# A change to a kernel

A Trainium2 kernel in Tile. Each change is traced through the code before it is run; then its result is given, and at the end why.

## The inputs

From the reference program:

~~~python
kernel_name = 'mk_adj_resnorm_d2_adj_1024_1dfe27'
def setup_inputs(seed: int = 0):
    np.random.seed(seed)
    _w = jnp.asarray
    def _rec_inputs():
        import jax
        import jax.numpy as jnp
        _gk = jax.random.key(seed)
        x = 7.22e-05 + 1 * jax.random.normal(jax.random.fold_in(_gk, 1), (2708, 1024), jnp.float32)
        _a = jax.random.bernoulli(jax.random.fold_in(_gk, 2), 0.00295421, (2708, 2708))
        _a = jnp.logical_or(_a, jnp.swapaxes(_a, -1, -2))
        _a = jnp.logical_or(_a, jnp.eye(2708, dtype=bool))
        adj = _a.astype(jnp.int32)
        return x, adj
    x, adj = _rec_inputs()
    def _L0_gnn_setup():
        import jax, jax.numpy as jnp
        import numpy as np
        N, D, O = (8192, 1024, 1024)
        key = jax.random.key(seed)
        ks = jax.random.split(key, 6)
        s = 1.0 / np.sqrt(D)
        x = jax.random.normal(ks[0], (N, D), dtype=jnp.float32)
        adj = jax.random.randint(ks[1], (N, N), 0, 2, dtype=jnp.int32)
        Wf = jax.random.normal(ks[2], (D, D), dtype=jnp.float32) * s
        Wg = jax.random.normal(ks[3], (D, D), dtype=jnp.float32) * s
        W = jax.random.normal(ks[4], (D, O), dtype=jnp.float32) * s
        bf = jnp.zeros((D,), dtype=jnp.float32)
        bg = jnp.zeros((D,), dtype=jnp.float32)
        bW = jnp.zeros((O,), dtype=jnp.float32)
        return {'x': x, 'adj': adj, 'Wf': Wf, 'bf': bf, 'Wg': Wg, 'bg': bg, 'W': W, 'bW': bW}
    _L0_gnn_all = _L0_gnn_setup()
    _L0_gnn_in = {k: v for k, v in _L0_gnn_all.items() if k in ('Wf', 'bf', 'Wg', 'bg', 'W', 'bW', )}
    del _L0_gnn_all
    def _L1_gnn_setup():
        import jax, jax.numpy as jnp
        import numpy as np
        N = 8192
        F_IN = 1024
        F_OUT = 1024
        ALPHA = 0.2
        NEG_INF = -9000000000000000.0
        key = jax.random.key(seed)
        k0, k1, k2, k3, k4 = jax.random.split(key, 5)
        input = jax.random.normal(k0, (N, F_IN), dtype=jnp.float32)
        W = jax.random.normal(k1, (F_IN, F_OUT), dtype=jnp.float32) * np.sqrt(2.0 / (F_IN + F_OUT)).astype(np.float32)
        a1 = jax.random.normal(k2, (F_OUT, 1), dtype=jnp.float32) * 0.05
        a2 = jax.random.normal(k3, (F_OUT, 1), dtype=jnp.float32) * 0.05
        adj = jax.random.randint(k4, (N, N), 0, 2, dtype=jnp.int32)
        return {'input': input, 'adj': adj, 'W': W, 'a1': a1, 'a2': a2}
    _L1_gnn_all = _L1_gnn_setup()
    _L1_gnn_in = {k: v for k, v in _L1_gnn_all.items() if k in ('W', 'a1', 'a2', )}
    del _L1_gnn_all
    return {
        "x": x,
        "adj": adj,
        "L0_gnn_Wf": _L0_gnn_in["Wf"],
        "L0_gnn_bf": _L0_gnn_in["bf"],
        "L0_gnn_Wg": _L0_gnn_in["Wg"],
        "L0_gnn_bg": _L0_gnn_in["bg"],
        "L0_gnn_W": _L0_gnn_in["W"],
        "L0_gnn_bW": _L0_gnn_in["bW"],
        "L1_gnn_W": _L1_gnn_in["W"],
        "L1_gnn_a1": _L1_gnn_in["a1"],
        "L1_gnn_a2": _L1_gnn_in["a2"],
    }
~~~

## The kernel

This version passes the check below. Parts that the changes do not touch are left out, as marked.

~~~python
from contextlib import ExitStack
import concourse.bass as bass
import concourse.tile as tile
from concourse import mybir
from concourse.masks import make_identity
from concourse._compat import with_exitstack
F32 = mybir.dt.float32
BF16 = mybir.dt.bfloat16
I32 = mybir.dt.int32
AF = mybir.ActivationFunctionType
ALU = mybir.AluOpType
AX = mybir.AxisListType
NEG = -9000000000000000.0
BIG = 3.4028234663852886e38
SLOPE = 0.2
EPS = 1e-5
def split_nodes(n):
    if n % 128 == 0:
        return [128] * (n // 128)
    nb = n // 128 + 1
    for k in range(nb):
        last = n - 128 * (nb - 1 - k) - 112 * k
        if 96 < last <= 128:
            return [128] * (nb - 1 - k) + [112] * k + [last]
    raise ValueError(n)
CAP = 40
NONE = 8192
SORTED = [10] + [7] * 4 + [6] * 13 + [5] * 30 + [4] * 28 + [3] * 9
BLOCKS = [
# ... lines 30 to 38 left out
GROUPS = [84]
# ... lines 40 to 42 left out
TILES = [SORTED[_g] for _g in GROUPS]
class InOrder:
    def __init__(self, tc, engine):
        self.tc, self.engine, self.last = tc, engine, None
    def __getattr__(self, name):
        op = getattr(self.engine, name)
        def run(*args, **kwargs):
            made = self.tc.keep_in_program_order(op(*args, **kwargs))
            if self.last is not None:
                self.tc.add_manual_dep(
                    made.ins, self.last,
                    mybir.DependencyInfo(mybir.DependencyClass.NoSync, mybir.DependencyReason.DATA),
                    reason="in order")
            self.last = made.ins.name
            return made
        return run
# ... lines 59 to 80 left out
def listed_path(ctx, tc, x, adj, Wf, bf, Wg, bg, W, bW, W1, a1, a2, out):
    nc = tc.nc
    P = 128
    N, D = x.shape
    KC = D // P
    H = D // 512
    TW = D + 4
    NB = (N + P - 1) // P
    nsize = [min(P, N - P * b) for b in range(NB)]
    NG = (N + 31) // 32
    nrows = [32] + [P] * (NB - 1)
# ... lines 92 to 94 left out
    QT = CAP // 4
    Q = 4
# ... lines 97 to 101 left out
    const = ctx.enter_context(tc.tile_pool(name="const", bufs=1))
    small = ctx.enter_context(tc.tile_pool(name="small", bufs=3))
    dram = ctx.enter_context(tc.tile_pool(name="dram", bufs=1, space=bass.MemoryType.DRAM))
    ps_t = ctx.enter_context(tc.tile_pool(name="ps_t", bufs=2, space=bass.MemoryType.PSUM))
    ps_m = ctx.enter_context(tc.tile_pool(name="ps_m", bufs=2, space=bass.MemoryType.PSUM))
    ps_s = ctx.enter_context(tc.tile_pool(name="ps_s", bufs=1, space=bass.MemoryType.PSUM))
    LD = dram.tile([N * Q, QT], I32, name="LD")
    T1 = dram.tile([N, TW], F32, name="T1")
    X1S = dram.tile([N, D], F32, name="X1S")
    ident = const.tile([P, P], F32, name="ident")
    make_identity(nc, ident)
    ones = const.tile([P, 1], F32, name="ones")
    nc.gpsimd.memset(ones, 1.0)
    ones3 = const.tile([35, P], BF16, name="ones3")
    nc.gpsimd.memset(ones3, 1.0)
    stack = const.tile([P, 32], F32, name="stack")
    rep = const.tile([P, Q, 32], F32, name="rep")
    quad = const.tile([P, Q], F32, name="quad")
# ... lines 120 to 127 left out
    SL = const.tile([P, NG, QT], I32, name="SL")
    SL0 = const.tile([P, NSL0, QT], I32, name="SL0")
    ids = const.tile([P, NB], I32, name="ids")
    nc.gpsimd.memset(ids[:, 0:1], 0)
    idq = const.tile([P, NG], I32, name="idq")
    flag = const.tile([1, 1], I32, name="flag")
    bad = const.tile([P, 4], F32, name="bad")
    f1 = const.tile([P, NB], F32, name="f1")
    nc.gpsimd.memset(f1, 0.0)
    s0 = const.tile([P, 1], F32, name="s0")
    rows3 = const.tile([35, D], BF16, name="rows3")
    c3, b3 = rows3[0:3], rows3[32:35]
    scores = [const.tile([P, Q, QT], F32, name=f"scores{i}") for i in range(2)]
    for t in scores:
        nc.gpsimd.memset(t, 0.0)
    def gather(engine, dst, table, idx, rows=N):
        return engine.indirect_dma_start(
            out=dst, out_offset=None, in_=table,
            in_offset=bass.IndirectOffsetOnAxis(ap=idx, axis=0), bounds_check=rows - 1, oob_is_err=False)
    wm = ctx.enter_context(tc.tile_pool(name="wm", bufs=1))
    M = wm.tile([P, KC, D], F32, name="M")
    rb = wm.tile([P, D], F32, name="rb")
    u1b = wm.tile([P, D], F32, name="u1b")
    u2b = wm.tile([P, D], F32, name="u2b")
    NSEG, SEG = 20, 136
    NCL = QT + 1
    with tc.tile_pool(name="pre", bufs=1) as pre:
        iota = pre.tile([P, N], F32, name="iota")
        nc.gpsimd.iota(iota, pattern=[[-1, N]], base=NONE, channel_multiplier=0,
                       allow_small_or_imprecise_dtypes=True)
        L = pre.tile([P, NB, CAP], F32, name="L")
        PL = pre.tile([P, NB, Q, QT], I32, name="PL")
        tot = pre.tile([P, NB], F32, name="tot")
        cnt = pre.tile([P, NB], F32, name="cnt")
        cls = pre.tile([P, NB], F32, name="cls")
# ... lines 163 to 165 left out
        none = pre.tile([P, 1], F32, name="none")
        nc.gpsimd.memset(none, float(NONE))
        def ramp(name, count, step, base, dtype=F32, part=0):
            t = pre.tile([P, count], dtype, name=name)
            nc.gpsimd.iota(t, pattern=[[step, count]], base=base, channel_multiplier=part,
                           allow_small_or_imprecise_dtypes=True)
            return t
# ... lines 173 to 175 left out
        highs = pre.tile([P, NG], F32, name="highs")
        rows512 = ramp("rows512", NB, 512, 0)
        part4 = ramp("part4", 1, 0, 0, part=4)
        lower = pre.tile([P, P], BF16, name="lower")
# ... lines 180 to 182 left out
        early = pre.tile([P, NB, NB], F32, name="early")
# ... lines 184 to 186 left out
        onesb = pre.tile([P, P], BF16, name="onesb")
        nc.gpsimd.memset(onesb, 1.0)
        qcol = pre.tile([P, 1], F32, name="qcol")
# ... lines 190 to 204 left out
        with tc.tile_pool(name="adjp", bufs=3) as adjp, tc.tile_pool(name="cands", bufs=2) as cands, \
                tc.tile_pool(name="wt", bufs=1) as wt, tc.tile_pool(name="stage", bufs=3) as stage:
            def row_parts(rest, dst):
                for i in range(3):
                    t = pre.tile([1, 512], BF16, name="part", bufs=2)
                    nc.gpsimd.tensor_copy(t, rest)
                    nc.gpsimd.dma_start(dst[i:i + 1], t)
                    if i < 2:
                        nxt = pre.tile([1, 512], F32, name="rest", bufs=3)
                        nc.gpsimd.tensor_tensor(nxt, rest, t, op=ALU.subtract)
                        rest = nxt
            WfT = wt.tile([P, KC, D], F32, name="WfT")
            half_tile = lambda: wt.tile([P, KC, 512], F32, name="halfT", bufs=2)
# ... lines 218 to 222 left out
            def load_weights(upto):
                while len(loaded) < min(upto, len(order)):
                    w, k = order[len(loaded)]
                    t = stage.tile([P, D], F32, name="rows")
                    act.dma_start(t, w[k * P:(k + 1) * P, :])
                    loaded.append(t)
            at = iter(range(len(order)))
            def turned(dst):
                n = next(at)
                load_weights(n + 3)
                t = loaded[n]
                for k0 in range(0, KC, 4):
                    pt = ps_t.tile([P, 4, P], F32, name="pt")
                    for i in range(4):
                        pe.transpose(pt[:, i, :], t[:, (k0 + i) * P:(k0 + i + 1) * P], ident)
                    act.copy(dst[:, k0:k0 + 4, :], pt)
            def weights():
                late = []
                def flush():
                    while late:
                        late.pop(0)()
                def m_product(k, h):
                    pm = ps_m.tile([P, H, 512], F32, name="pm")
                    for i in range(KC):
                        pe.matmul(pm[:, 0, :], WfT[:, i, k * P:(k + 1) * P], WgT[h][:, i, :],
                                  start=(i == 0), stop=(i == KC - 1))
                    late.append(lambda: act.copy(M[:, k, h * 512:(h + 1) * 512], pm[:, 0, :]))
                def c_product(h):
                    half = slice(h * 512, (h + 1) * 512)
                    pm = ps_m.tile([P, H, 512], F32, name="pm")
# ... lines 253 to 257 left out
                    def take():
                        crow = pre.tile([1, 512], F32, name="rest", bufs=3)
                        act.copy(crow, pm[0:1, 0, :])
                        act.copy(rb[64:128, half], pm[64:128, 0, :])
                        for q in range(2):
                            act.copy(rb[32 * q:32 * q + 32, half], pm[64 + 32 * q:96 + 32 * q, 0, :])
                        row_parts(crow, c3[:, half])
                    late.append(take)
                def u_product(h, wT):
                    half = slice(h * 512, (h + 1) * 512)
                    pm = ps_m.tile([P, H, 512], F32, name="pm")
# ... lines 269 to 272 left out
                    def take():
                        for j, u in enumerate((u1b, u2b)):
                            mine, other = 64 * j, 64 - 64 * j
                            act.copy(u[mine:mine + 64, half], pm[mine:mine + 64, 0, :])
                            for q in (0, 32):
                                act.copy(u[other + q:other + q + 32, half], pm[mine + q:mine + q + 32, 0, :])
                    late.append(take)
                four = pre.tile([32, P], F32, name="four")
                for i, v in enumerate((bg, bf, a1, a2)):
                    act.dma_start(four[8 * i:8 * i + 8], v.rearrange("(k p) -> k p" if i < 2 else "(k p) o -> k (p o)", p=P))
                cols = pre.tile([P, 4, KC], F32, name="cols")
# ... lines 284 to 287 left out
                pt = ps_t.tile([P, 4, P], F32, name="pt")
# ... lines 289 to 292 left out
                for k in range(KC):
# ... lines 294 to 298 left out
                    if k in (2, 5):
                        half = slice(k // 3 * 512, k // 3 * 512 + 512)
                        brow = pre.tile([1, 512], F32, name="rest", bufs=3)
# ... lines 302 to 306 left out
                t = pre.tile([P, KC], F32, name="bfbg")
                t1 = pre.tile([P, 1], F32, name="bfbg1")
                nc.vector.scalar_tensor_tensor(t, bfc, 1.0, bgc, op0=ALU.mult, op1=ALU.mult, accum_out=t1)
                pt = ps_t.tile([P, 4, P], F32, name="pt")
# ... lines 311 to 334 left out
            def lists(b):
                n = nsize[b]
                t = adjp.tile([P, N], I32, name="adj")
# ... lines 338 to 342 left out
                cand = cands.tile([P, NSEG, 8], F32, name="cand")
# ... lines 344 to 351 left out
                j2 = cands.tile([P, CAP], F32, name="j2")
                nc.vector.tensor_scalar(j2[:n], L[:n, b, :], 0.0, 0.0, op0=ALU.is_gt, op1=ALU.add,
                                        accum_out=cnt[:n, b:b + 1])
                j3 = cands.tile([P, QT], F32, name="j3")
                nc.vector.tensor_scalar(j3[:n], fours[:n], cnt[:n, b:b + 1], 0.0, op0=ALU.is_lt, op1=ALU.add,
                                        accum_out=cls[:n, b:b + 1])
            def keep_lists(b):
                n = nsize[b]
                act.activation(PL[:n, b], L[:n, b].rearrange("p (t q) -> p q t", q=Q), AF.Relu,
                                     scale=-1.0, bias=none[:n])
                act.dma_start(LD.rearrange("(n q) t -> n (q t)", q=Q)[b * P:b * P + n, :],
                                    PL[:n, b].rearrange("p q t -> p (q t)"))
# ... lines 364 to 377 left out
        eq = pre.tile([P, NB, NCL], F32, name="eq")
        gt = pre.tile([P, NB, NCL], F32, name="gt")
        nc.vector.tensor_tensor(eq, bc(cls, 2, [P, NB, NCL]), bc(classes, 1, [P, NB, NCL]), op=ALU.is_equal)
        nc.vector.tensor_tensor(gt, bc(cls, 2, [P, NB, NCL]), bc(classes, 1, [P, NB, NCL]), op=ALU.is_gt)
        sumb = pre.tile([P, 2, NCL], BF16, name="sumb")
# ... lines 383 to 385 left out
        pt = ps_t.tile([P, 4, P], F32, name="pt")
        pe.matmul(pt[:, 0, :NCL], lower, sumb[:, 0, :], start=True, stop=False)
        pe.matmul(pt[:, 0, :NCL], onesb, sumb[:, 1, :], start=False, stop=True)
        same = pre.tile([P, NB, NB], F32, name="same")
        nc.vector.tensor_tensor(same, bc(cls, 2, [P, NB, NB]), bc(cls, 1, [P, NB, NB]), op=ALU.is_equal)
        nc.vector.tensor_mul(same, same, early)
        rank = pre.tile([P, 2, NB], F32, name="rank")
# ... lines 393 to 395 left out
        ranki = pre.tile([P, NB], I32, name="ranki")
        nc.vector.tensor_add(ranki, rank[:, 0, :], rank[:, 1, :])
        hl = pre.tile([P, 2, NB], I32, name="hl")
        nc.vector.tensor_scalar(hl[:, 0, :], ranki, 5, None, op0=ALU.logical_shift_right)
        nc.vector.tensor_scalar(hl[:, 1, :], ranki, 31, None, op0=ALU.bitwise_and)
        hlf = pre.tile([P, 2, NB], F32, name="hlf")
        nc.vector.tensor_copy(hlf, hl)
        low = pre.tile([P, NB, 32], F32, name="low")
        nc.vector.tensor_tensor(low, bc(hlf[:, 1, :], 2, [P, NB, 32]), bc(lows, 1, [P, NB, 32]), op=ALU.is_equal)
        low4 = pre.tile([P, NB, 2, 32], BF16, name="low4")
        act.activation(low4[:, :, 0, :], low, AF.Copy, scale=part4)
        nc.vector.tensor_tensor(low4[:, :, 1, :], low, bc(rows512, 2, [P, NB, 32]), op=ALU.mult)
        hot = pre.tile([P, NB, NG], BF16, name="hot")
# ... lines 409 to 412 left out
        pt = ps_t.tile([P, 4, P], F32, name="pt")
# ... lines 414 to 417 left out
        at64 = pre.tile([64, NG], F32, name="at64")
        nc.vector.tensor_copy(at64, pt[:64, 0, :NG])
        pt = ps_t.tile([P, 4, P], F32, name="pt")
# ... lines 421 to 427 left out
        t = pre.tile([P, NB], F32, name="badt")
        nc.vector.scalar_tensor_tensor(t, tot, 1.0, cnt, op0=ALU.mult, op1=ALU.not_equal, accum_out=bad[:, 1:2])
        t = pre.tile([P, NB], F32, name="badu")
        nc.vector.tensor_scalar(t, cnt, 0.0, 0.0, op0=ALU.is_equal, op1=ALU.add, accum_out=bad[:, 2:3])
        t = pre.tile([P, NB], F32, name="badv")
        nc.vector.tensor_scalar(t, L[:, :, 0], float(NONE), 0.0, op0=ALU.is_gt, op1=ALU.add,
                                accum_out=bad[:, 3:4])
    def turn(rows, n, dst, halves=False):
        pts = []
        for k0 in range(0, KC, 4):
            pt = ps_t.tile([P, 4, P], F32, name="pt")
            at = slice(64, 64 + n) if halves and k0 and n < P else slice(0, n)
            for k in range(4):
                pe.transpose(pt[:, k, :n], rows[at, (k0 + k) * P:(k0 + k + 1) * P], ident[at, at])
            pts.append(pt)
        yield
        for k0, pt in zip(range(0, KC, 4), pts):
            if halves and k0 and n == P:
                for a, b in ((0, 64), (64, 0)):
                    act.copy(dst[:, k0:k0 + 4, a:a + 64], pt[:, :, b:b + 64])
            else:
                act.copy(dst[:, k0:k0 + 4, :n], pt[:, :, :n])
    def product(n, xT, w, row=None):
        pm = ps_m.tile([P, H, 512], F32, name="pm")
        for h in range(H):
            half_product(pm, h, n, xT, w, row)
        return pm
    def half_product(pm, h, n, xT, w, row=None):
        c = slice(h * 512, (h + 1) * 512)
        if row is not None:
            pe.matmul(pm[:n, h, :], ones3[row:row + 3, :n], rows3[row:row + 3, c], start=True, stop=False)
        for k in range(KC):
            pe.matmul(pm[:n, h, :], xT[:, k, :n], w[:, k, c],
                      start=(row is None and k == 0), stop=(k == KC - 1))
    def two_products(n, xT, w, row=None):
        halves = [ps_m.tile([P, H, 512], F32, name="pm") for h in range(H)]
        for h in range(H):
            half_product(halves[h], h, n, xT, w, row)
        return halves
    def split_product(xT, w, parts, row=None, pm=None):
        pm = ps_m.tile([P, H, 512], F32, name="pm") if pm is None else pm
        for h in range(H):
            c = slice(h * 512, (h + 1) * 512)
            if row is not None:
                pe.matmul(pm[:32, h, :], ones3[row:row + 3, :32], rows3[row:row + 3, c], start=True, stop=False)
            for k in range(KC // Q):
                for p in range(Q):
                    i = p * KC // Q + k
                    pe.matmul(pm[32 * p:32 * p + 32, h, :], xT[:, i, :32], w[:, i, c],
                              start=(k == 0 and (row is None or p > 0)), stop=(k + 1 == KC // Q))
        yield
        act.copy(parts, flat(pm))
        yield
        pm = ps_m.tile([P, H, 512], F32, name="pm")
        for h in range(H):
            pe.matmul(pm[:, h, :], rep, parts[:, h * 512:(h + 1) * 512], start=True, stop=True)
        return pm
    def whole(steps):
        while True:
            try:
                next(steps)
            except StopIteration as end:
                return end.value
    flat = lambda pm: pm.rearrange("p h d -> p (h d)")
    def scatter(table, idx, src):
        pool.indirect_dma_start(
            out=table, out_offset=bass.IndirectOffsetOnAxis(ap=idx, axis=0), in_=src,
            in_offset=None, bounds_check=N - 1, oob_is_err=False)
    def norm(z, n, made=None):
        st = small.tile([P, H, 6], F32, name="bst")
        mv = small.tile([P, 2], F32, name="mv")
# ... lines 499 to 503 left out
        var, r, t = (small.tile([P, 1], F32, name=s) for s in ("var", "rstd", "newton"))
# ... lines 505 to 508 left out
        for _ in range(3):
# ... lines 510 to 512 left out
        sh = small.tile([P, 1], F32, name="sh")
# ... lines 514 to 516 left out
    MOST = max(sum(TILES[g] for g in gs) for gs in groups)
# ... lines 518 to 520 left out
        units, at = [], 0
# ... lines 522 to 533 left out
    class Layer:
        def __init__(self, units, rings, width, table, stp, batched, flight=None):
            self.flight, self.issued = flight, []
            self.units, self.table, self.width, self.stp, self.batched = units, table, width, stp, batched
            self.first = {g: i for i, g in enumerate(g for u in units for g in u.gs)}
            self.slots = [(t, i) for t in rings for i in range(t.shape[1])]
            self.count = len(self.slots)
            self.order = [(u, g, t) for u in units for _, g, t in u.tiles]
            assert all(self.first[g] < NSL0 for _, g, _ in self.order[:self.count])
            self.next, self.free, self.most = 0, set(), len(self.order)
        def marks(self, tiles):
            return (4, 12, tiles) if self.batched else range(1, tiles + 1)
        def rows(self, m):
            t, k = self.slots[m % self.count]
            return t[:, k, :self.width]
        def gathers(self, latest=None):
# ... lines 550 to 556 left out
            for m in ready:
# ... lines 558 to 560 left out
                if self.flight is not None:
                    if len(self.issued) >= self.flight:
                        tc.add_manual_dep(
# ... lines 564 to 567 left out
        def soft(self, u):
            sc, shape = u.sc, [P, u.G, u.T]
            mq = small.tile([P, Q], F32, name="mq")
            dve.tensor_reduce(mq[:, :u.G], sc, AX.X, ALU.max)
            m4 = small.tile([32, Q, Q], F32, name="m4")
            for q in range(Q):
                dve.tensor_copy(m4[:, :u.G, q], mq[32 * q:32 * q + 32, :u.G])
            m1 = small.tile([32, Q], F32, name="m1")
# ... lines 576 to 580 left out
            u.st = self.stp.tile([P, MOST, 32], F32, name="st")
# ... lines 582 to 591 left out
            u.rs = small.tile([P, Q], F32, name="rs")
            dve.tensor_reduce(u.rs[:, :u.G], sc, AX.X, ALU.add)
        def sums(self, u, po, hooks, y):
            pt = ps_t.tile([P, 4, P], F32, name="pt")
            place = lambda k, h: 32 * ((k + 2 * h) % 4)
            for h in range(H):
                for k in range(u.G):
                    j = place(k, h)
                    pe.matmul(pt[j:j + 32, 0, h:h + 1], stack, u.rs[:, k:k + 1], start=True, stop=True)
            ri = small.tile([P, H], F32, name="ri")
            spans = [(slice(0, P), slice(0, H))] if u.G == 4 else \
                [(slice(j, j + 32), slice(h, h + 1)) for h in range(H) for j in (place(0, h),)]
            for rows, h in spans:
                dve.reciprocal(ri[rows, h], pt[rows, 0, h])
            index = {(k, t): m for m, (k, g, t) in enumerate(u.tiles)}
            queues = []
            for c in range(4):
                two = [(k, h) for h, k in enumerate((c, (c + 2) % 4)) if k < u.G]
                queues.append([(k, h, t) for t in range(u.T) for k, h in two if t < TILES[u.gs[k]]])
            done, halves, freed = 0, {}, []
            marks = self.marks(len(u.tiles))
            while any(queues):
                now = [q.pop(0) for q in queues if q]
                for k, h, t in now:
                    j = place(k, h)
                    pe.matmul(po[j:j + 32, h, :], u.st[:, u.col[k, t], :],
                              self.rows(u.at + index[k, t])[:, h * 512:(h + 1) * 512],
                              start=(t == 0), stop=(t == TILES[u.gs[k]] - 1))
                for k, h, t in now:
                    halves[k, t] = halves.get((k, t), 0) + 1
                    if halves[k, t] == H:
                        freed.append(u.at + index[k, t])
                        if done + 1 in marks:
                            self.free.update(freed)
                            self.gathers(freed[-1])
                            freed = []
                        for f in hooks.get(done, []):
                            f()
                        done += 1
            for k, fs in sorted(hooks.items()):
                if k >= done:
                    for f in fs:
                        f()
            for h in range(H):
                rows = slice(0, P) if u.G == 4 else slice(place(0, h), place(0, h) + 32)
                c = slice(h * 512, (h + 1) * 512)
                act.activation(y[rows, c], po[rows, h, :], AF.Copy, scale=ri[rows, h:h + 1])
    def masked(u):
        o = small.tile([P, Q, QT], F32, name="off")[:, :u.G, :u.T]
        dve.tensor_scalar(o, SL[:, u.gs[0]:u.gs[0] + u.G, :u.T], float(N), -1e30, op0=ALU.is_ge, op1=ALU.mult)
        return o
    def load_lists(b):
        for g in groups[b]:
            gather(pool, SL[:, g, :], LD[:, :], idq[:, g:g + 1], N * Q)
    def spread(v, n, name):
        qd = small.tile([P, Q], F32, name=name)
        dve.tensor_scalar(qd[:n], quad[:n], v, None, op0=ALU.mult)
        return qd
    ring = ctx.enter_context(tc.tile_pool(name="ring", bufs=1)).tile([P, R0, TW], F32, name="ring")
    with ExitStack() as s0s:
        new_pool = lambda name, bufs: s0s.enter_context(tc.tile_pool(name=name, bufs=bufs))
        Wt = new_pool("w0", 1).tile([P, KC, D], F32, name="Wt")
        tp, frp = new_pool("tp", 2), new_pool("frp", Q)
        stp, xp, yp, jp = (new_pool(n, 1) for n in ("stp0", "xp", "yp", "jp0"))
        zs = new_pool("zp", 1).tile([P, TW], F32, name="z")
        seq = [1, 0, *range(2, NB)]
        units = cut(R0, 2, seq)
        lay = Layer(units, [ring], D, x, stp, False)
        xb, q, qd, F, Fr, xTs, yTs, Wp, y, Z = ({} for _ in range(10))
        def load_x(b):
            xb[b] = xp.tile([P, D], F32, name="xb") if b > 0 else zs[:, :D]
            gather(pool, xb[b][:nrows[b]], x, ids[:nrows[b], b:b + 1])
        def dot(a, v, n, col):
            j = jp.tile([P, D], BF16, name="j")
            dve.scalar_tensor_tensor(j[:n], a, 1.0, v[:n], op0=ALU.mult, op1=ALU.mult, accum_out=col)
        def q_dot(b):
            n = nrows[b]
            qs = small.tile([P, 1], F32, name="qs")
            dot(xb[b][:n], rb, n, qs[:n])
            qd[b] = spread(qs[:n], n, "qd")
        def q_spread(b):
            n = nrows[b]
            pt = ps_t.tile([P, 4, P], F32, name="pt")
            pe.matmul(pt[:, 0, :Q], rep[:n], qd.pop(b)[:n], start=True, stop=True)
            yield
            q[b] = small.tile([P, Q], F32, name="q")
            dve.tensor_scalar(q[b], pt[:, 0, :Q], s0, None, op0=ALU.add)
        def x_turn(b):
            xTs[b] = tp.tile([P, KC, P], F32, name="xT")
            for _ in turn(xb[b], nrows[b], xTs[b]):
                pass
        def f_product(b):
            F[b] = product(nrows[b], xTs.pop(b), M, 0)
        def replicate(b, k):
            Fr[b, k] = frp.tile([P, D], F32, name="Fr")
            for p in range(Q):
                act.copy(Fr[b, k][32 * p:32 * p + 32, :], flat(F[b])[32 * k:32 * k + 32, :])
        def dots(u, lo, hi):
            for m in range(lo, hi):
                k, g, t = u.tiles[m]
                dot(lay.rows(u.at + m), Fr[u.b, k], P, u.sc[:, k, t:t + 1])
        def soft(u):
            dve.tensor_tensor(u.sc, u.sc, q[u.b][:, :u.G].unsqueeze(2).to_broadcast([P, u.G, u.T]), op=ALU.add)
            dve.scalar_tensor_tensor(u.sc, u.sc, 0.0, masked(u), op0=ALU.max, op1=ALU.add)
            lay.soft(u)
        def load_residual(b):
            t, at = lay.slots[(lay.next + b + 2 - NB) % lay.count]
            Z[b] = zs if b + 2 < NB else t[:, at, :]
            gather(pool, Z[b][:nrows[b], :D], x, ids[:nrows[b], b:b + 1])
        def close(b):
            n, m, z = nrows[b], valid[b], Z.pop(b)
            pm = Wp.pop(b)
            def add(h):
                c = slice(h * 512, (h + 1) * 512)
                dve.tensor_add(z[:n, c], pm[h][:n, h, :], z[:n, c])
            if b + 1 < NB:
                dve.tensor_add(z[:n, :D], flat(pm)[:n], z[:n, :D])
            steps = norm(z, n, None if b + 1 < NB else add)
            next(steps)
            yield
            for _ in steps:
                pass
            sp.dma_start(X1S[start[b]:start[b] + m, :], z[:m, :D])
            yield
# ... lines 716 to 721 left out
        def first_gathers(g0, g1):
            at = lay.first[g0]
            dve.tensor_scalar(SL0[:, at:at + g1 - g0], SL[:, g0:g1, :], float(N - 1), None, op0=ALU.min)
            lay.gathers()
        load_x(1)
        load_x(0)
# ... lines 728 to 730 left out
        q_dot(0)
        lay.most = len(units[0].tiles) // 2
        first_gathers(1, 5)
        x_turn(1)
        spread0, spread1 = q_spread(0), q_spread(1)
        next(spread1)
        load_x(2)
        lay.most = len(units[0].tiles)
        lay.gathers()
        load_lists(2)
        lay.most += len(units[1].tiles)
        first_gathers(0, 1)
        x_turn(0)
        halves = two_products(P, xTs.pop(1), M, 0)
        pool.memset(zs[:, D:], 0.0)
        load_lists(3)
        next(spread0)
        for steps in (spread1, spread0):
            for _ in steps:
                pass
        xTs[2] = tp.tile([P, KC, P], F32, name="xT")
        turn2 = turn(xb[2], nrows[2], xTs[2])
        next(turn2)
        small_f = split_product(xTs.pop(0), M, yp.tile([P, D], F32, name="y"), 0,
                                ps_s.tile([P, H, 512], F32, name="po"))
        next(small_f)
        for k in range(Q):
            Fr[1, k] = frp.tile([P, D], F32, name="Fr")
        for ks in ((0, 1), (2, 3)):
            for h in range(H):
                c = slice(h * 512, (h + 1) * 512)
                for k in ks:
                    for p in range(Q):
                        act.copy(Fr[1, k][32 * p:32 * p + 32, c], halves[h][32 * k:32 * k + 32, h, :])
            for _ in turn2:
                pass
        next(small_f)
        q_dot(2)
        load_x(3)
        load_lists(4)
        f_product(2)
        spread2 = q_spread(2)
        next(spread2)
        Fr[0, 0] = zs[:, :D]
        act.copy(Fr[0, 0], flat(whole(small_f)))
        act.dma_start(Wt, W.rearrange("(k p) d -> p k d", p=P))
        dots(units[0], 0, len(units[0].tiles))
        lay.most = len(lay.order)
        for g in range(5, max(g for _, g, _ in lay.order[:lay.count]) + 1, 4):
            first_gathers(g, g + 4)
        soft(units[0])
        for _ in spread2:
            pass
        closing, loaded = iter(()), 3
        for k, u in enumerate(units):
            nxt = units[k + 1] if k + 1 < len(units) else None
            b = u.b
            back = seq[k - 1] if k > 0 else None
            ahead = seq[k + 2] if k + 2 < NB else None
            first = k == 0
            po = ps_s.tile([P, H, 512], F32, name="po")
            y[b] = yp.tile([P, D], F32, name="y")
            if back is not None:
                for _ in yTs[back][1]:
                    pass
            reps = list(range(len(nxt.gs))) if nxt is not None and not first else []
            for r in reps[:1]:
                replicate(nxt.b, r)
            next(closing, None)
            if loaded is not None:
                q_dot(loaded)
                loaded = None
            next(closing, None)
            for r in reps[1:3]:
                replicate(nxt.b, r)
            if nxt is None:
                for _ in closing:
                    pass
                Wp[back] = product(P, yTs.pop(back)[0], Wt, 32)
            lay.sums(u, po, {12: [lambda s=closing: [None for _ in s]]}, y[b])
            closing = iter(())
            if ahead is not None and not first:
                x_turn(ahead)
# ... lines 814 to 816 left out
            if back is not None and nxt is not None:
                load_residual(back)
                if back > 0:
                    Wp[back] = product(P, yTs.pop(back)[0], Wt, 32)
                else:
                    Wp[back] = whole(split_product(yTs.pop(back)[0], Wt, frp.tile([P, D], F32, name="Fr"), 32))
            if k + 2 == NB:
                load_residual(b)
            spreading = iter(())
            if ahead is not None and not first:
                spreading = q_spread(ahead)
                next(spreading)
            for r in reps[3:]:
                replicate(nxt.b, r)
# ... lines 831 to 834 left out
            yT = tp.tile([P, KC, P], F32, name="xT")
            steps = turn(y[b], nrows[b], yT, halves=True)
            next(steps)
            yTs[b] = yT, steps
            if k + 2 == NB:
                for _ in steps:
                    pass
            if k + 4 < NB and not first:
                load_lists(seq[k + 4])
            if nxt is not None:
                dots(nxt, 0, len(nxt.tiles))
            for _ in spreading:
                pass
            if nxt is not None:
                soft(nxt)
            if back is not None:
                closing = close(back)
                next(closing)
        b = NB - 1
        load_residual(b)
        for _ in yTs[b][1]:
            pass
        Wp[b] = two_products(P, yTs.pop(b)[0], Wt, 32)
        for _ in closing:
            pass
        for _ in close(b):
            pass
    with ExitStack() as s1s:
        new_pool = lambda name, bufs: s1s.enter_context(tc.tile_pool(name=name, bufs=bufs))
        tp, yp, zp, ovp = (new_pool(n, 1) for n in ("tp1", "yp1", "zp1", "ovp"))
        stp = new_pool("stp1", 2)
        x1 = [rb, u1b]
        z1 = [u2b, zp.tile([P, D], F32, name="z1")]
        more = new_pool("ring1", 1).tile([P, R1 - R0, TW], F32, name="more")
        order1 = sorted(range(NB), key=lambda b: (sum(TILES[g] for g in groups[b]), b))
        units = cut(R1, Q, order1)
        lay = Layer(units, [ring, more], TW, T1[:, :], stp, True, 5)
        done1 = {b: i for i, b in enumerate(order1)}
        for u in units:
            g, at = u.gs[0], lay.first[u.gs[0]]
            if u.at < lay.count:
                dve.tensor_scalar(SL0[:, at:at + u.G], SL[:, g:g + u.G, :], float(N - 1), None, op0=ALU.min)
        fq = ovp.tile([P, NB, Q], F32, name="fq")
        f1q = ovp.tile([P, NB, Q], F32, name="f1q")
        dve.tensor_tensor(fq, f1.unsqueeze(2).to_broadcast([P, NB, Q]), quad.unsqueeze(1).to_broadcast([P, NB, Q]),
                          op=ALU.mult)
        pt = ps_t.tile([P, 4, P], F32, name="pt")
        pe.matmul(pt[:, 0, :Q * NB], rep, fq.rearrange("p b q -> p (b q)"), start=True, stop=True)
        dve.tensor_copy(f1q.rearrange("p b q -> p (b q)"), pt[:, 0, :Q * NB])
        def scores1(u):
            for k, g in enumerate(u.gs):
                at = [lay.slots[(u.at + m) % lay.count] for m, tile in enumerate(u.tiles) if tile[0] == k]
                t0 = 0
                while t0 < len(at):
                    t, s = at[t0]
                    step = at[t0 + 1][1] - s if t0 + 1 < len(at) and at[t0 + 1][0] is t else 0
                    c = 1
                    while step > 0 and t0 + c < len(at) and at[t0 + c][0] is t and at[t0 + c][1] == s + c * step:
                        c += 1
                    dve.tensor_scalar(u.sc[:, k, t0:t0 + c], t[:, s:s + (c - 1) * step + 1:max(step, 1), D],
                                      f1q[:, u.b, k:k + 1], None, op0=ALU.add)
                    t0 += c
            dve.scalar_tensor_tensor(u.sc, u.sc, SLOPE, u.sc, op0=ALU.mult, op1=ALU.max)
            dve.tensor_add(u.sc, u.sc, masked(u))
            lay.soft(u)
        def close1(b, pm):
            m, xt, z = valid[b], x1[done1[b] % 2], z1[done1[b] % 2]
            sp.dma_start(xt[:m], X1S[start[b]:start[b] + m, :])
            last = b == order1[-1]
            def add(h):
                c = slice(h * 512, (h + 1) * 512)
                dve.scalar_tensor_tensor(z[:m, c], pm[h][:m, h, :], 0.0, xt[:m, c], op0=ALU.max, op1=ALU.add)
            if not last:
                dve.scalar_tensor_tensor(z[:m], flat(pm)[:m], 0.0, xt[:m], op0=ALU.max, op1=ALU.add)
            for _ in norm(z, m, add if last else None):
                pass
            yield
            scatter(out, ids[:m, b:b + 1], z[:m])
        over = ovp.tile([P, NG, QT], F32, name="over")
        def mark_over(b):
            for g in groups[b]:
                if g == 0:
                    for q in range(Q):
                        pool.memset(over[32 * q:32 * q + valid[0], 0, TILES[0]:], 1.0)
                elif TILES[g] < QT:
                    pool.memset(over[:, g, TILES[g]:], 1.0)
        def count_over():
            dve.scalar_tensor_tensor(over, SL, float(N), over, op0=ALU.is_lt, op1=ALU.mult)
            dve.tensor_reduce(bad[:, 0:1], over, AX.XY, ALU.add)
            dve.tensor_reduce(bad[:, 0:1], bad, AX.X, ALU.add)
            pt = ps_t.tile([P, 4, P], F32, name="pt")
            pe.matmul(pt[0:1, 0, 0:1], bad[:, 0:1], ones, start=True, stop=True)
            act.copy(flag, pt[0:1, 0, 0:1])
        lay.gathers()
        pool.memset(over, 0.0)
        scores1(units[0])
        closing = iter(())
        for k, u in enumerate(units):
            b = u.b
            po = ps_s.tile([P, H, 512], F32, name="po")
            y = yp.tile([P, D], F32, name="y1")
            lay.sums(u, po, {6: [lambda s=closing: [None for _ in s]]}, y)
            yT = tp.tile([P, KC, P], F32, name="yT")
            for _ in turn(y, nrows[b], yT, halves=True):
                pass
            if k + 1 == NB:
                prod = two_products(P, yT, M)
            elif b > 0:
                prod = product(P, yT, M)
            else:
                prod = whole(split_product(yT, M, z1[1]))
# ... lines 946 to 948 left out
            if k == NB // 2 + 1:
                count_over()
            if k + 1 < NB:
                scores1(units[k + 1])
            closing = close1(b, prod)
            if k + 1 < NB:
                next(closing)
            if k + 2 == NB:
                unfit = nc.values_load(flag[0:1, 0:1])
        for _ in closing:
            pass
# ... lines 960 to 976 left out
):
    nc = tc.nc
    P = 128
    N, D = x.shape
    KC = D // P
    H = D // 512
    size = split_nodes(N)
    NB = len(size)
# ... lines 985 to 992 left out
    NG = len(groups)
    gw = [sum(size[i] for i in g) for g in groups]
    goff = [off[g[0]] for g in groups]
    const = ctx.enter_context(tc.tile_pool(name="const", bufs=1))
    small = ctx.enter_context(tc.tile_pool(name="small", bufs=2))
    dram = ctx.enter_context(tc.tile_pool(name="dram", bufs=1, space=bass.MemoryType.DRAM))
    ps_m = ctx.enter_context(tc.tile_pool(name="ps_m", bufs=2, space=bass.MemoryType.PSUM))
    ps_t = ctx.enter_context(tc.tile_pool(name="ps_t", bufs=2, space=bass.MemoryType.PSUM))
    ps_o = ctx.enter_context(tc.tile_pool(name="ps_o", bufs=2, space=bass.MemoryType.PSUM))
    fts = dram.tile([NB * P, D], F32, name="fts")
    x1s = dram.tile([N, D], F32, name="x1s")
    V = const.tile([P, NB, D], F32, name="V")
    VT = V.rearrange("p b (k n) -> p b k n", k=KC)
    G = const.tile([P, KC * N], F32, name="G")
    gT = G.rearrange("p (k n) -> p k n", k=KC)
    ident = const.tile([P, P], F32, name="ident")
    make_identity(nc, ident)
    eps = const.tile([P, 1], F32, name="eps")
    nc.vector.memset(eps, EPS)
    bft = const.tile([P, KC], F32, name="bft")
    bgt = const.tile([P, KC], F32, name="bgt")
    f1 = const.tile([P, NB], F32, name="f1")
    f2 = const.tile([P, NB], F32, name="f2")
    turn = [0]
    def evac(dst, src):
        turn[0] += 1
        if turn[0] % 2:
            nc.vector.tensor_copy(dst, src)
        else:
            nc.scalar.copy(dst, src)
    def transpose_rows(rows, n, dst):
        for k0 in range(0, KC, 4):
            pt = ps_t.tile([P, 4, P], F32, name="pt")
            for k in range(4):
                nc.tensor.transpose(pt[:, k, :n], rows[:n, (k0 + k) * P:(k0 + k + 1) * P], ident[:n, :n])
            evac(dst[:, k0:k0 + 4, :n], pt[:, :, :n])
    with tc.tile_pool(name="wring", bufs=8) as wring, tc.tile_pool(name="bwp", bufs=1) as bwp:
# ... lines 1030 to 1032 left out
        NXS = (KC * N - xs0) // D
        def load_x(i):
            xs = G[:, xs0 + (i % NXS) * D:xs0 + (i % NXS + 1) * D]
            nc.sync.dma_start(xs[:size[i]], x[off[i]:off[i] + size[i], :])
            return xs
        def x_group(g):
            rows = [load_x(i) for i in groups[g]]
            for i, r in zip(groups[g], rows):
                transpose_rows(r, size[i], VT[:, i])
        def f_group(g):
# ... lines 1043 to 1046 left out
            for o in range(KC):
                pm = ps_m.tile([P, 512], F32, name="pm")
# ... lines 1049 to 1064 left out
        bw2 = bwp.tile([H, 512], F32, name="bw2")
# ... lines 1066 to 1073 left out
        for o in range(KC):
            t = wring.tile([P, KC, P], F32, tag="w", name="wg")
# ... lines 1076 to 1078 left out
        for o in range(KC):
            for g in range(NG):
                ib, w = groups[g], size[groups[g][0]]
                nb = len(ib)
                pm = ps_m.tile([P, 512], F32, name="pm")
# ... lines 1084 to 1088 left out
            t = wring.tile([P, D], F32, tag="w", name="ww")
            nc.sync.dma_start(t, W[o * P:(o + 1) * P, :])
            ww.append(t)
        for i in range(NB):
            n = size[i]
            po = ps_o.tile([P, H, 512], F32, name="po")
            for h in range(H):
                nc.tensor.matmul(po[:n, h, :], ident[:H, h:h + 1].to_broadcast([H, n]), bw2,
                                 start=True, stop=False)
                for k in range(KC):
                    nc.tensor.matmul(po[:n, h, :], VT[:, i, k, :n], ww[k][:, h * 512:(h + 1) * 512],
                                     start=False, stop=(k == KC - 1))
            for h in range(H):
                evac(V[:n, i, h * 512:(h + 1) * 512], po[:n, h, :])
    att = ctx.enter_context(tc.tile_pool(name="att", bufs=2))
    S, NM, RS = {}, {}, {}
    def mask_chunk(i, g):
        n, s = size[i], S[i][:size[i], goff[g]:goff[g] + gw[g]]
        ad = ADJ[i, g][:n, :gw[g]]
        m = ad.bitcast(F32)
        nc.vector.tensor_scalar(m, ad, 0.0, BIG, op0=ALU.is_gt, op1=ALU.mult)
        nc.vector.scalar_tensor_tensor(s, m, NEG, s, op0=ALU.add, op1=ALU.min)
    ADJ = {}
    def load_adj(i, g):
        t = att.tile([P, 512], I32, name="adj")
        nc.sync.dma_start(t[:size[i], :gw[g]], adj[off[i]:off[i] + size[i], goff[g]:goff[g] + gw[g]])
        ADJ[i, g] = t
    def soft(i):
        n = size[i]
        NM[i] = small.tile([P, 1], F32, name="nm")
        RS[i] = small.tile([P, 1], F32, name="rs")
        nc.vector.tensor_reduce(NM[i][:n], S[i][:n], AX.X, ALU.max, negate=True)
        nc.scalar.activation(S[i][:n], S[i][:n], AF.Exp, bias=NM[i][:n], accum_out=RS[i][:n])
    def attend(i, hooks):
        n = size[i]
        po = ps_o.tile([P, H, 512], F32, name="po")
        def turn_group(q):
            pt = ps_t.tile([P, 4, P], F32, name="pt")
            for b, j in enumerate(groups[q]):
                nc.tensor.transpose(pt[:size[j], b, :n], S[i][:n, off[j]:off[j] + size[j]], ident[:n, :n])
            st = att.tile([P, 4, P], F32, name="sT")
            jn = [size[j] for j in groups[q]]
            if len(set(jn)) == 1:
                evac(st[:jn[0], :len(jn), :n], pt[:jn[0], :len(jn), :n])
            else:
                for b, m in enumerate(jn):
                    evac(st[:m, b, :n], pt[:m, b, :n])
            return st
        st = turn_group(0)
        for q in range(NG):
            nxt = turn_group(q + 1) if q + 1 < NG else None
            for b, j in enumerate(groups[q]):
                for h in range(H):
                    nc.tensor.matmul(po[:n, h, :], st[:size[j], b, :n], V[:size[j], j, h * 512:(h + 1) * 512],
                                     start=(j == 0), stop=(j == NB - 1))
            for f in hooks.get(q, []):
                f()
            st = nxt
        return po
    def finish(i, po, xt, zt, res, dst, relu):
        n = size[i]
        rows = slice(off[i], off[i] + n)
        nc.sync.dma_start(xt[:n], res[rows, :])
        ri = small.tile([P, 1], F32, name="ri")
        nc.vector.reciprocal(ri[:n], RS[i][:n])
        st = small.tile([P, H, 6], F32, name="bst")
        mv = small.tile([P, 2], F32, name="mv")
        for h in range(H):
            c = slice(h * 512, (h + 1) * 512)
            if relu:
                nc.scalar.activation(zt[:n, c], po[:n, h, :], AF.Relu, scale=ri[:n])
                nc.vector.tensor_add(zt[:n, c], zt[:n, c], xt[:n, c])
            else:
                nc.vector.scalar_tensor_tensor(zt[:n, c], po[:n, h, :], ri[:n], xt[:n, c],
                                               op0=ALU.mult, op1=ALU.add)
            nc.vector.bn_stats(st[:n, h, :], zt[:n, c])
        nc.vector.bn_aggr(mv[:n], st[:n])
        sd = small.tile([P, 1], F32, name="sd")
# ... lines 1167 to 1170 left out
    def scores0(i):
        n = size[i]
        fT = att.tile([P, KC, P], F32, name="fT", bufs=1)
        nc.sync.dma_start(fT[:, :, :n], fts[i * P:(i + 1) * P, :].rearrange("p (k n) -> p k n", k=KC)[:, :, :n])
        S[i] = att.tile([P, N], F32, name="S")
        for g in range(NG):
            load_adj(i, g)
            pm = ps_m.tile([P, 512], F32, name="pm")
# ... lines 1179 to 1184 left out
    at = KC * D
# ... lines 1186 to 1197 left out
    for i in range(NB):
        hooks = {}
        if i + 1 < NB:
            scores0(i + 1)
            hooks[1] = [lambda: soft(i + 1)]
        else:
            for k in range(KC):
# ... lines 1205 to 1207 left out
        po = attend(i, hooks)
        finish(i, po, S[i][:, D:2 * D], S[i][:, 0:D], x, x1s, False)
    def x1_block(i):
        r = rot[i % 4]
        nc.sync.dma_start(r[:size[i]], x1s[off[i]:off[i] + size[i], :])
        transpose_rows(r, size[i], xT1[i % 2])
    x1_block(0)
    for i in range(NB):
# ... lines 1216 to 1218 left out
        po = ps_o.tile([P, H, 512], F32, name="po")
# ... lines 1220 to 1228 left out
        pt = ps_t.tile([P, 4, P], F32, name="pt")
        nc.tensor.transpose(pt[:, 0, :n], f2[:n, i:i + 1].to_broadcast([n, P]), ident[:n, :n])
        evac(f2b[:, off[i]:off[i] + n], pt[:, 0, :n])
    def score1(i, g):
        n = size[i]
        if g == 0:
            S[i] = att.tile([P, N], F32, name="S")
        load_adj(i, g)
        s = S[i][:n, goff[g]:goff[g] + gw[g]]
        nc.scalar.activation(s, f2b[:n, goff[g]:goff[g] + gw[g]], AF.Identity, bias=f1[:n, i:i + 1])
        nc.vector.scalar_tensor_tensor(s, s, SLOPE, s, op0=ALU.mult, op1=ALU.max)
        mask_chunk(i, g)
# ... lines 1241 to 1249 left out
        po = attend(i, hooks)
        finish(i, po, rot[i % 2], rot[2 + i % 2], x1s, out, True)
_INS = ['x', 'adj', 'L0_gnn_Wf', 'L0_gnn_bf', 'L0_gnn_Wg', 'L0_gnn_bg', 'L0_gnn_W', 'L0_gnn_bW',
        'L1_gnn_W', 'L1_gnn_a1', 'L1_gnn_a2']
_OUTS = [((2708, 1024), 'float32')]
def kernel(**inputs):
# ... lines 1256 to 1262 left out
    for name in _INS:
        a = _np.ascontiguousarray(inputs[name])
        arrays[f"in_{name}_dram"] = a
        args.append(nc.dram_tensor(f"in_{name}_dram", a.shape, _mybir.dt.from_np(a.dtype), kind="ExternalInput").ap())
    for i, (shape, dtype) in enumerate(_OUTS):
        dt = _mybir.dt.from_np(_np.dtype(dtype))
        args.append(nc.dram_tensor(f"out_{i}_dram", shape, dt, kind="ExternalOutput").ap())
# ... lines 1270 to 1275 left out
~~~

## The check

Each version is built for the chip and then run in the instruction-level simulator with its race detector on. The run must end, and the outputs must be finite and agree with the reference within bounds. A version can fail by a data race, a semaphore race, a deadlock, NaN or inf, wrong values, a read of memory that it has not written, or a refusal by the build. The simulator fills memory that was never written with NaN and refuses most reads of bytes that still belong to an earlier tile. Tile gives a tile its slot at its first write; tiles of one tag take their slots in the order in which the code first writes them, while other ready work may be reordered; a deadlock over slots is found when the kernel is built.

## Change 1, to the kernel above

~~~diff
--- before.py
+++ after.py
@@ -861,8 +861,8 @@
             pass
     with ExitStack() as s1s:
         new_pool = lambda name, bufs: s1s.enter_context(tc.tile_pool(name=name, bufs=bufs))
-        tp, yp, zp, ovp = (new_pool(n, 1) for n in ("tp1", "yp1", "zp1", "ovp"))
-        stp = new_pool("stp1", 2)
+        yp, zp, ovp = (new_pool(n, 1) for n in ("yp1", "zp1", "ovp"))
+        stp, tp = (new_pool(n, 2) for n in ("stp1", "tp1"))
         x1 = [rb, u1b]
         z1 = [u2b, zp.tile([P, D], F32, name="z1")]
         more = new_pool("ring1", 1).tile([P, R1 - R0, TW], F32, name="more")
@@ -929,33 +929,41 @@
         pool.memset(over, 0.0)
         scores1(units[0])
         closing = iter(())
+        turned = {}
         for k, u in enumerate(units):
             b = u.b
             po = ps_s.tile([P, H, 512], F32, name="po")
             y = yp.tile([P, D], F32, name="y1")
-            lay.sums(u, po, {6: [lambda s=closing: [None for _ in s]]}, y)
+            lay.sums(u, po, {12: [lambda s=closing: [None for _ in s]]}, y)
+            closing = iter(())
+            prods = {c: product(P, turned.pop(c), M) for c in list(turned)}
             yT = tp.tile([P, KC, P], F32, name="yT")
-            for _ in turn(y, nrows[b], yT, halves=True):
-                pass
-            if k + 1 == NB:
-                prod = two_products(P, yT, M)
-            elif b > 0:
-                prod = product(P, yT, M)
+            steps = turn(y, nrows[b], yT, halves=True)
+            next(steps)
+            if b == 0:
+                for _ in steps:
+                    pass
+                prods[b] = whole(split_product(yT, M, z1[1]))
             else:
-                prod = whole(split_product(yT, M, z1[1]))
+                turned[b] = yT
             for i in (2 * k, 2 * k + 1):
                 if i < NB:
                     mark_over(i)
+            if k + 1 < NB:
+                scores1(units[k + 1])
+            for _ in steps:
+                pass
             if k == NB // 2 + 1:
                 count_over()
-            if k + 1 < NB:
-                scores1(units[k + 1])
-            closing = close1(b, prod)
-            if k + 1 < NB:
+            for c, pm in prods.items():
+                closing = close1(c, pm)
                 next(closing)
             if k + 2 == NB:
                 unfit = nc.values_load(flag[0:1, 0:1])
+        prod = two_products(P, turned.pop(b), M)
         for _ in closing:
+            pass
+        for _ in close1(b, prod):
             pass
     return unfit
 @with_exitstack
~~~

### Trace

**Step 1. The diff, hunk by hunk.**
- Hunk 1: pool "tp1" goes from `bufs=1` to `bufs=2` (tag "yT", `[P, KC, P]` F32). "yp1", "zp1", "ovp" and "stp1" keep their counts; the pool order changes.
- Hunk 2a: `turned = {}` is added and the hook key moves from 6 to 12. After `sums`, `closing = iter(())`, then `prods` holds the product of the block turned one trip earlier (tag "pm", four banks in two slots).
- Hunk 2b: `turn` is split: transposes at `next(steps)`, ACT copies after `scores1(units[k + 1])` (tag "pt", two one-bank slots). Block 0 is turned and multiplied at once.
- Hunk 2c: `count_over()` moves behind `scores1`; `close1` runs for each entry of `prods`.
- Hunk 2d: after the loop come `two_products` for the last block, the drain of `closing`, and the last `close1`.

**Step 2. Space.** One more yT slot is 8 * 128 * 4 = 4096 bytes per partition. Does it fit? `R0`, `R1`, `NSL0` and `cut` are left out, and "ring" and "more" together hold `R1` rows of 1028 * 4 = 4112 bytes, so the total cannot be formed. If `R1` was chosen to fill the memory, 4096 bytes could be too much. This stays open as a risk. PSUM does not grow: ps_t 2 banks, ps_m 4, ps_s 2, which is all 8.

**Step 3. Names.** `listed_path` already has `def turned(dst)`, which `weights()` calls. Both are the same local, so after `turned = {}` a later call from `weights` would call a dict. The weights work writes `WfT` from pool "wt" and tiles of `pre`, and both `with` blocks have closed before layer 1, so no call remains. The comprehension's `c` is its own. The loop's `for c, pm in prods.items()` rebinds an outer `c` and `pm`, but `half_product`, `split_product`, `add` and `close1` bind their own. The names are safe.

**Step 4. First trips.** `SORTED` has 1+4+13+30+28+9 = 85 entries, so `TILES[0] = SORTED[84] = 3`. Block 0 has the one group 0, sum 3. A block of four groups has at least 12, so `order1[0]` is 0.

k=0: `closing` is empty and `prods` is `{}`. `next(steps)` issues eight transposes into two pt tiles. `if b == 0` drains the copies and `split_product(yT, M, z1[1])` gives `prods[0]`. `scores1(units[1])` runs; the second drain of `steps` does nothing. `close1(0, pm)` takes index 0: `x1[0]` = rb, `z1[0]` = u2b, and stops at its `yield`.

k=1: the hook scatters block 0. `turned` is empty, so `prods` is `{}`. The block's yT enters `turned` before its copies are issued, but they are issued in the same trip by `for _ in steps`. `closing` stays empty.

k=2: `prods` takes block `order1[1]`, reading the yT filled at k=1. `close1` uses `x1[1]`, `z1[1]`. The earlier use of `z1[1]` as `parts` was read by the `rep` matmuls at k=0; Tile orders that read before this write. No unwritten byte is read.

**Step 5. Does the hook always fire?** In `sums`, key 12 is met at `done == 12`, or by the tail `if k >= done`. With 3 tiles the tail fires, with exactly 12 tiles `12 >= 12` fires, and with about 19 the loop fires. `lambda s=closing` binds the generator before `closing = iter(())` replaces it. No scatter is dropped.

**Step 6. Deadlock over pt.** From `next(steps)` until the copies, both ps_t slots are held, and `scores1` runs between. Does it need a pt? Its printed lines are DVE operations, `masked(u)` and `lay.soft(u)`. `soft` is partly left out. The layer 0 loop gives evidence: there, except in the last two trips, `next(steps)` is followed by `soft(nxt)`, and the copies come only in the next trip at `for _ in yTs[back][1]`. A pt first written in `soft` would wait there on later in-order ACT copies, so the passing build makes it likely that `soft` takes none. `count_over` does take one; the change puts it after the drain. The `sums` pt precedes the transposes and is freed by `dve.reciprocal`.

**Step 7. Cycles across the in-order queues, middle trip k=10.** PE: sums(10), product of index 9, transposes of index 10. ACT: y(10), the soft of unit 11, copies of yT(10). DVE: reciprocal(10), scores1(11), close1 of index 9. Pool: the scatter of index 8 inside sums(10), with gathers around it.

The soft of unit 11 waits for the rows of unit 11, whose slots are freed by sums(10) or earlier. The pool scatter waits for the norm of index 8, issued at the end of trip 9 from a product that PE ran in trip 9. That precedes sums(10), so gathers behind the scatter do not wait on themselves. ACT copies wait only on transposes already queued ahead. PE in trip 11 needs pt slots freed by those copies and `u.st` of unit 11, both issued in trip 10. `gathers` is partly left out, but its call points and marks (4, 12, tiles) are unchanged. No cycle appears.

**Step 8. Slot lifetimes.** yT(10) is first written at the end of trip 10; yT(9) was read by the product earlier in that trip. yT(11) reuses the slot of yT(9), whose last reader is already issued. The pm of index 9 is read by `close1` in trip 10; trip 11 takes the other slot. y (one slot) is rewritten in sums(11), after transposes(10). `z1[i % 2]` is written in trip i+1, scattered in sums(i+2), and rewritten in trip i+3. Every wait points backwards.

**Step 9. Last trips.** NB = 22. `count_over` at k=12 follows `mark_over(20)` and `mark_over(21)` at k=10, and `flag` is loaded at k=20, after it.

At k=21 `prods` holds index 20, `scores1` is skipped, the copies drain, and `close1` runs to its `yield`. Index 20 is not `order1[-1]`, so it receives one tile and uses `flat(pm)`. After the loop `b` is the last block; `turned.pop(b)` finds its yT. `two_products` needs two pm slots: one may still hold index 20, but its DVE reader is already issued. The list goes to the only `close1` with `last` true, matching `pm[h][:m, h, :]`. It uses `x1[1]`, `z1[1]`; index 20 uses the 0 pair. All 22 blocks are scattered once.

**Step 10. Operands and values.** `product(P, ...)` with 128 rows is what blocks other than 0 and the last used. Block 0 keeps `split_product` with 32 columns. The halves swap in `turn` is untouched. Matmul order within each product is the same, so numbers do not move. The Trainium skill's PSUM page says engines on one bank must be kept apart; each reader here works on its own pt or pm tile, with Tile's dependencies between PE write and ACT or DVE read.

**Step 11. Weighing.** No ordering, lifetime or value fault survives. The riskiest new access is the delayed ACT copy out of the two pt tiles, closed by `for _ in steps` before `count_over`, the next `sums` and the next product. The one open fault is a refusal for lack of SBUF from the extra 4096 bytes, which hidden `R1` decides. The forecast is a pass, with H as the main alternative.

Verdict before the run: it passes the check (chance of passing: 76 in 100).

### Result

The version passed the check. It also gave the right result on a Trainium2 chip.

## Why change 1 passed

A near version deadlocked:

~~~text
DeadlockException: Deadlock detected!
Tile pt_11357 (needed by I-11358, InstMatmult from kernel.py::50) is waiting for a slot of tag 'pt' (without tag= or offset=, a tile's tag is its name) of pool 'ps_t' (bufs=2); all of that tag's slots are held by pt_11344, pt_11349.
If the tiles on a line above must be live at the same time, raise bufs= for their tag or give some of them another tag.
  line 1278, in kernel: with _tile.TileContext(nc) as tc:
~~~

From that version to this one:

~~~diff
--- before.py
+++ after.py
@@ -950,10 +950,10 @@
                 if i < NB:
                     mark_over(i)
-            if k == NB // 2 + 1:
-                count_over()
             if k + 1 < NB:
                 scores1(units[k + 1])
             for _ in steps:
                 pass
+            if k == NB // 2 + 1:
+                count_over()
             for c, pm in prods.items():
                 closing = close1(c, pm)
~~~

The easiest place to break was the span in which both "pt" slots are held. `next(steps)` runs the transposes of `turn`, which first write two "pt" tiles; `ps_t` has `bufs=2`. Only the ACT copies after the `yield` release them, and the change delays those copies until after `scores1(units[k + 1])`. No new "pt" may be first written in that span if an instruction ahead of those copies on ACT waits for it.

`count_over` writes one: `pt = ps_t.tile(...)` followed by `pe.matmul(pt[0:1, 0, 0:1], bad[:, 0:1], ones, ...)`. The near version called it at `k == NB // 2 + 1`, before the drain. Its message fits: an InstMatmult needs a "pt" slot while pt_11344 and pt_11349 hold both. They are the two tiles of `turn`, and the waiting matmul is that of `count_over`: the two versions differ only in where that call stands, and moving it behind the drain removes the deadlock. The copies that would release them are written later, behind `act.copy(flag, pt[0:1, 0, 0:1])`, which needs that matmul.

Here `for _ in steps: pass` stands before `count_over`, so the releasing copies come first. The passing kernel drained `turn` at once, which protected the same call there. The rule comes from the message, the check's statement on slots (first writes of a tag go in program order) and the kernel's `InOrder` queue on ACT, which keeps `act.copy(flag, pt[0:1, 0, 0:1])` ahead of the copies. The near version gave no program, so nothing of it reached a chip; this version was also right on one.

The trace in hindsight. The forecast was right. Step 6 decided it: `count_over` does take a "pt", and "the change puts it after the drain". The near version's message confirms that hazard.

Step 7 has one false phrase, "ACT copies wait only on transposes already queued ahead". The copies into yT(10) also wait for the product of index 8, which read the same of the two yT slots in trip 9; that is earlier, so no cycle follows. Step 8's trips for `z1[i % 2]` hold in full only for indices 1 to 18: index 0 is written in trip 0 and scattered in sums(1), and the last tiles are scattered or rewritten after the loop, so the order is still safe.

The result settles step 2's doubt, which rested on the left-out `R1`: the extra 4096 bytes fit. It also fits step 6's inference that the partly left-out `soft` takes no "pt", and step 7's reliance on the partly left-out `gathers`.

To carry over. When the copies that empty a full set of PSUM slots are moved later, check every call left between the tile's write and those copies for another tile of the same tag.
